# A change to a kernel

A Trainium2 kernel in raw Bass. Each change is traced through the code before it is run; then its result is given, and at the end why.

## The inputs

From the reference program:

~~~python
kernel_name = 'mk_gps_d1_gnn_r8_9b27e5'
~~~

The reference program's inputs, by name, type and shape:

~~~text
x: float32 [12500, 256]
src: int32 [200000]
dst: int32 [200000]
edge_type_8: int32 [200000]
edge_weight: float32 [200000]
L0_gnn_weight: float32 [8, 256, 256]
L0_gnn_root: float32 [256, 256]
L0_gnn_bias: float32 [256]
L0_mix_wq: float32 [256, 256]
L0_mix_bq: float32 [256]
L0_mix_wk: float32 [256, 256]
L0_mix_bk: float32 [256]
L0_mix_wv: float32 [256, 256]
L0_mix_bv: float32 [256]
L0_mix_wo: float32 [256, 256]
L0_mix_bo: float32 [256]
L0_ffn_router_w1: float32 [256, 128]
L0_ffn_router_b1: float32 [128]
L0_ffn_router_w2: float32 [128, 6]
L0_ffn_router_b2: float32 [6]
L0_ffn_expert_w1: float32 [6, 256, 256]
L0_ffn_expert_b1: float32 [6, 256]
L0_ffn_expert_w2: float32 [6, 256, 256]
L0_ffn_expert_b2: float32 [6, 256]
L0_ffn_expert_w3: float32 [6, 256, 256]
L0_ffn_expert_b3: float32 [6, 256]
~~~

## The kernel

This version passes the check below. Parts that the changes do not touch are left out, as marked.

~~~python
import concourse.bass as bass
from concourse import mybir
from concourse.alu_op_type import AluOpType as ALU
from contextlib import ExitStack
F32 = mybir.dt.float32
F32R = mybir.dt.float32r
I32 = mybir.dt.int32
ACT = mybir.ActivationFunctionType
AX = mybir.AxisListType
N, C, E, REL = 12500, 256, 200000, 8
HEADS, EXPERTS = 8, 6
P = 128
KC = C // P
NT = P
SUB = 4
NS = SUB * NT
SUPER = -(-N // NS)
TILES_N = -(-N // NT)
LAST_T = TILES_N - SUB * (SUPER - 1)
LAST_W = LAST_T * NT
LAST_ROWS = N - (TILES_N - 1) * NT
# ... lines 22 to 26 left out
TROWS = SUB * SUPER
ROWS, LIN = 125, 1600
PART = LIN // 4
# ... lines 30 to 34 left out
PAD = (RANGE + 1) * P
NOWHERE = 1.0e9
PLAIN = 4
# ... lines 38 to 45 stand in the diff
DEN_EPS = 1e-6
def gps_layer(nc, x, src, dst, etype, ew, g_w, g_root, g_b, wq, bq, wk, bk, wv, bv, wo, bo,
              r_w1, r_b1, r_w2, r_b2, e_w1, e_b1, e_w2, e_b2, e_w3, e_b3, out):
    assert BLOCKS >= REAL_BLOCKS and E == ROWS * LIN and LAST_T == 2
    y_tab = nc.dram_tensor("y_tab", [N * REL, C], F32).ap()
    xt_tab = nc.dram_tensor("xt_tab", [SUPER, P, 2 * KC * NS], F32).ap()
    seg_tab = nc.dram_tensor("seg_tab", [E], F32).ap()
    etab = nc.dram_tensor("etab", [E + PAD, 3], F32).ap()
    x_tab = nc.dram_tensor("x_tab", [TILES_N * NT, C], F32).ap()
    dpad = nc.dram_tensor("dpad", [-(-E // P), P], I32).ap()
    def tiles_of(s):
        return SUB if s < SUPER - 1 else LAST_T
    whole = ExitStack()
    with whole:
        def sbuf(scope, name, shape, dt=F32):
            return scope.enter_context(nc.sbuf_tensor(name, shape, dt))
        def psum(scope, name, shape=(P, 512)):
            return scope.enter_context(nc.psum_tensor(name, list(shape), F32))
        def sem(name):
            return whole.enter_context(nc.semaphore(name))
        ident = sbuf(whole, "ident", [P, P])
        head_mask = sbuf(whole, "head_mask", [P, P])
        iota_w = sbuf(whole, "iota_w", [P, P])
        eps_ln = sbuf(whole, "eps_ln", [P, 1])
        BQ, RB1, EB1, EB2, NB = 0, 2, 3, 15, 27
        bias_t = sbuf(whole, "bias_t", [P, 32])
        lo_row = sbuf(whole, "lo_row", [1, TROWS], I32)
        more_row = sbuf(whole, "more_row", [1, TROWS], I32)
# ... lines 74 to 80 stand in the diff
        with ExitStack() as px:
            wkv_lo = sbuf(px, "wkv_lo", [P, KC, 2 * C], F32R)
        eq = sbuf(whole, "eq", [P, KC, NS])
        pa = ExitStack()
        with pa:
# ... lines 86 to 93 left out
            std = sbuf(pa, "std", [P, SUB])
            rstd = sbuf(pa, "rstd", [P, SUB])
# ... lines 96 to 107 stand in the diff
            LAST = BLOCKS - 3 * P
            FULL = E // BE - 3 * P
# ... lines 110 to 113 left out
            scan_f, scan_b, acc_e = (flat[0:ROWS, i * LIN:(i + 1) * LIN] for i in range(3))
            lin_d = sbuf(pa, "lin_d", [P, LIN], I32)
            lin_t = sbuf(pa, "lin_t", [P, LIN], I32)
            lin_w = sbuf(pa, "lin_w", [P, LIN])
# ... lines 118 to 142 left out
            lin3 = sbuf(pa, "lin3", [P, LIN, 3])
            wkv_raw = lin3[:, :, :].rearrange("p k c -> p (k c)")[:, 0:KC * 2 * C].rearrange("p (k n) -> p k n", k=KC)
            lin3_i = lin3[:, :, :].bitcast(I32)
# ... lines 146 to 152 left out
            flag_row = sbuf(pa, "flag_row", [1, 1], I32)
# ... lines 154 to 160 stand in the diff
            xb_set = sem("xb_set")
            xt_out = [sem(f"xt_out{i}") for i in range(2)]
# ... lines 163 to 170 stand in the diff
                sem(n) for n in ("wkv_in", "wr_in", "small_in", "bkv_in", "rows_in_e", "lin_in"))
            pads_set, ident_set, consts_set, misc_full, misc_free = (
                sem(n) for n in ("pads_set", "ident_set", "consts_set", "misc_full", "misc_free"))
            eps_set, bgo_in = (sem(n) for n in ("eps_set", "bgo_in"))
# ... lines 175 to 188 stand in the diff
            def _(sp):
                def load(s):
                    if s < SUPER - 1:
# ... lines 192 to 194 left out
                    r0 = (TILES_N - 1) * NT
                    sp.dma_start(xs[:, s % 2, 0, :], x[r0 - NT:r0, :]).then_inc(x_in[s % 2], 16)
                    sp.dma_start(xs[0:LAST_ROWS, s % 2, 1, :], x[r0:N, :]).then_inc(x_in[s % 2], 16)
# ... lines 198 to 221 left out
                def edge_loads(u):
# ... lines 223 to 233 left out
                    if u == 8:
# ... lines 235 to 241 stand in the diff
                    if t == 1:
                        store_x(s)
                    if t == 2 and s + 2 < SUPER:
# ... lines 245 to 248 left out
                    edge_loads(u)
# ... lines 250 to 260 stand in the diff
                                 yst[0:rows, u % 2, :, :].rearrange("p r c -> p (r c)")).then_inc(y_out[u % 2], 16)
                for i in range(2):
# ... lines 263 to 269 stand in the diff
                    act.dma_start(wr_raw[:, 0, 4 * h:4 * h + 4, :], g_w[4 * h:4 * h + 4, 0:P, :].rearrange("r p n -> p r n")
                                  ).then_inc(wr_in, 16)
                for i, w in enumerate((wk, wv)):
# ... lines 273 to 285 left out
                def high(s):
# ... lines 287 to 289 left out
                    W = tiles_of(s) * NT
# ... lines 291 to 305 left out
                act.activation(wkv_hi[:, :, :], wkv_raw[:, :, :], ACT.Copy).then_inc(wkv_hi_set, 1)
                for u in range(TILES_N):
                    s, t = u // SUB, u % SUB
                    h = u % 2
                    more = s + 1 < SUPER
                    if more and t == SUB - 1:
                        high(s + 1)
                    for b in range(YB):
                        act.wait_ge(y_mm, YB * u + b + 1)
                        if b == 0 and u < 2:
                            act.wait_ge(w_split, YB)
                        if b == 0 and u >= 2:
                            act.wait_ge(y_out[h], 16 * (u // 2))
# ... lines 319 to 330 stand in the diff
                            normalise(s + 1)
            @block.gpsimd
            def _(pool):
# ... lines 334 to 369 left out
                pool.wait_ge(flag_set, 1)
# ... lines 371 to 373 left out
                with pool.If(disorder > 0):
                    uses = pool.alloc_register("brute_uses")
                    pool.reg_mov(uses, 1)
                    with pool.Fori(0, ROWS) as j:
                        used = pool.snap(uses, min_val=1, max_val=ROWS)
                        pool.wait_ge(brute_used, used)
# ... lines 380 to 385 stand in the diff
                    full = 16 * (s // 2 + 1 + (s == SUPER - 1))
# ... lines 387 to 403 left out
                def low(s):
                    W = tiles_of(s) * NT
# ... lines 406 to 414 left out
                def relation(r):
# ... lines 416 to 426 stand in the diff
                def by_tile(n, dest, c):
                    nb = P if c < 3 else LAST
                    turned(n, dest[:, c * BE:c * BE + nb * BT].rearrange("p (b q) -> p q b", q=BT),
                           misc[:, :].rearrange("p (q b) -> p q b", q=BT)[:, :, 0:nb])
# ... lines 431 to 518 left out
                def borders():
                    dve.wait_ge(misc_full, M_ENDS + 1)
                    dve.tensor_copy(edge_r[:, :, 0:ROWS],
                                    misc[0:REL, :].rearrange("p (a b) -> p a b", a=4)[:, :, 0:ROWS]).then_inc(misc_free, 1)
# ... lines 523 to 551 left out
                def count_all_pairs():
                    disorder = dve.value_load(flag_row[0:1, 0:1], min_val=0, max_val=1 << 24)
                    with dve.If(disorder > 0):
# ... lines 555 to 558 left out
                        with dve.Fori(0, ROWS):
                            arrived = dve.snap(loads, min_val=16, max_val=16 * ROWS)
                            dve.wait_ge(brute_in, arrived)
# ... lines 562 to 570 left out
                            dve.sem_inc(brute_used, 1)
                def edges(u):
                    if u == 1:
                        dve.wait_ge(misc_full, M_BIAS + 1)
                        dve.tensor_copy(bias_t[:, 0:NB], misc[:, 0:NB]).then_inc(misc_free, 1)
# ... lines 576 to 643 left out
                    if u == 30:
# ... lines 645 to 647 left out
                        dve.tensor_copy(more_row[:, :], misc[0:1, P:P + TROWS]).then_inc(misc_free, 1)
# ... lines 649 to 652 left out
                    if u == 53:
                        dve.wait_ge(misc_full, M_WORST + 1)
                        dve.tensor_tensor(worst[0:1, 2:3], worst[0:1, 1:2], misc[0:1, 0:1], ALU.add).then_inc(misc_free, 1)
                        dve.drain()
                        dve.tensor_copy(flag_row[:, :], worst[0:1, 2:3]).then_inc(flag_set, 1)
# ... lines 658 to 663 left out
                    if u == 56 + 2 * REL:
                        dve.sem_inc(brute_used, 1)
# ... lines 666 to 670 left out
                    if 75 <= u < 79:
                        part = slice((u - 75) * PART, (u - 74) * PART)
                        dve.reciprocal(scan_f[:, part], acc_e[:, part])
                        dve.drain()
# ... lines 675 to 682 stand in the diff
                low(0)
                for r in range(1, YB):
                    relation(r)
                dve.wait_ge(wkv_hi_set, 1)
                dve.tensor_tensor(wkv_lo[:, :, :], wkv_raw[:, :, :], wkv_hi[:, :, :].bitcast(F32), ALU.subtract
                                  ).then_inc(wkv_split, 1)
# ... lines 689 to 705 stand in the diff
                        if t == 1:
# ... lines 707 to 711 left out
                    if u == 1:
# ... lines 713 to 721 stand in the diff
                    pe.wait_ge(xn_ready, s + 1)
# ... lines 723 to 728 left out
                def in_parts(out_ap, hi, lo, src_hi, src_lo):
                    parts = [(a(k), b(k)) for k in range(KC) for a, b in ((hi, src_hi), (hi, src_lo), (lo, src_hi))]
# ... lines 731 to 743 stand in the diff
                        pe.transpose(misc[:, 0:NB], bias_rows[0:NB, :], ident[0:NB, 0:NB]).then_inc(misc_full, 1)
                    if 12 <= u < 20:
# ... lines 746 to 751 left out
                        for q in range(BT):
                            last = pe.matmul(misc[:, q * P:q * P + nb], ones[0:nb, :], diag[0:nb, n % 2, q, 0:nb],
# ... lines 754 to 762 left out
                    if u == 50:
                        pe.wait_ge(ends_done, 1)
                        pe.wait_ge(misc_free, M_ENDS)
                        for i in range(4):
                            last = pe.transpose(misc[0:REL, i * P:i * P + ROWS], ends[0:ROWS, i, :], ident[0:ROWS, 0:ROWS])
                        last.then_inc(misc_full, 1)
                    if u == 52:
                        pe.wait_ge(worst_done, 1)
                        pe.wait_ge(misc_free, M_WORST)
                        pe.matmul(misc[0:1, 0:1], worst[0:ROWS, 0:1], one_c[0:ROWS, 0:1], start=True, stop=True
                                  ).then_inc(misc_full, 1)
                    if u == 54:
                        pe.wait_ge(fills_done, 1)
                        pe.wait_ge(misc_free, M_FILL)
                        for i in range(2):
# ... lines 778 to 785 stand in the diff
                    s, t = u // SUB, u % SUB
                    if t == 0:
# ... lines 788 to 800 stand in the diff
                            pe.wait_ge(w_split, b + 1)
                        if n >= 3:
                            pe.wait_ge(y_ev, n - 2)
# ... lines 804 to 815 stand in the diff
            wqr_hi = sbuf(pc, "wqr_hi", [P, 2, KC, C], F32R)
            wqr_lo = sbuf(pc, "wqr_lo", [P, 2, KC, C], F32R)
            rw2_sb = sbuf(pc, "rw2_sb", [P, EXPERTS])
            rb2_sb = sbuf(pc, "rb2_sb", [P, EXPERTS])
# ... lines 820 to 828 stand in the diff
            mv = sbuf(pc, "mv_c", [P, SUB, 2])
# ... lines 830 to 832 left out
            with ExitStack() as px:
                xn = sbuf(px, "xn_c", [P, SUB, C])
            ft_lo = sbuf(pc, "ft_lo", [P, KC, NS], F32R)
            with ExitStack() as px:
                wo_sb = sbuf(px, "wo_sb", [P, KC, C])
                kv_t = sbuf(px, "kv_t", [P, KC, P])
                stage_r = sbuf(px, "stage_r", [P, KC, P])
# ... lines 840 to 842 left out
            with ExitStack() as px:
                xk = sbuf(px, "xk", [P, 2, 2, KC, NS], F32R)
# ... lines 845 to 858 left out
            rw = sbuf(pc, "rw", [P, 2, SUB])
# ... lines 860 to 865 stand in the diff
                xring = sbuf(px, "xring", [P, C])
            row_lo = sbuf(pc, "row_lo", [P, SLOTS, PT, C], F32R)
            xlo = sbuf(pc, "xlo", [P, C], F32R)
            with ExitStack() as px:
                sel = sbuf(px, "sel", [P, BUFS, PT, NT])
            hot_r = sbuf(pc, "hot_r", [P, BUFS, PT, NT], F32R)
            with ExitStack() as px:
                xold = sbuf(px, "xold", [P, C])
                xhi = sbuf(px, "xhi", [P, C], F32R)
# ... lines 875 to 890 left out
            NBANK = 6
            bank = [psum(pc, f"bank{i}") for i in range(NBANK)]
# ... lines 893 to 932 left out
            items_full = sem("items_full")
            emptied = {"act": sem("act_emptied"), "dve": sem("dve_emptied")}
            rden_ready, acc_full, x1_done = (sem(n) for n in ("rden_ready", "acc_full", "x1_done"))
            var_c, std_c, xn_c, d_ready, ex_ready, gap_ready, g2_ready, gate_ready = (
                sem(n) for n in ("var_c", "std_c", "xn_c", "d_ready", "ex_ready", "gap_ready", "g2_ready", "gate_ready"))
            y_ready, y_stored, xc_in, x1_in = (sem(n) for n in ("y_ready", "y_stored", "xc_in", "x1_in"))
            ft_hi_set, h_set, q_set = (sem(n) for n in ("ft_hi_set", "h_set", "q_set"))
            w_in = [sem(f"w{i}_in") for i in range(3)]
            b3_zero, b3_hi_set = (sem(n) for n in ("b3_zero", "b3_hi_set"))
            wqr_in, wqr_hi_set, wqr_split = (sem(n) for n in ("wqr_in", "wqr_hi_set", "wqr_split"))
            xk_in = [sem(f"xk_in{i}") for i in range(2)]
            key_proj, key_z, key_e, key_f, key_sum, kv_set = (
                sem(n) for n in ("key_proj", "key_z", "key_e", "key_f", "key_sum", "kv_set"))
            KEY_SUM, KEY_BANK = 2, 3
            w_hi_set, w_split_c, small_c = (sem(n) for n in ("ew_hi_set", "ew_split", "small_c"))
            sel_ready, hi_ready, lo_ready, portion_used = (
                sem(n) for n in ("sel_ready", "hi_ready", "lo_ready", "portion_used"))
            tab_in = [sem(f"tab_in{i}") for i in range(2)]
            rows_in = [sem(f"rows_in{g}") for g in range(SLOTS)]
            xtab_in, xold_in, xrows_in, xrows_split, xsum_done, xnew_set, xnew_out, base_set, x_tab_done, xsum_free = (
                sem(n) for n in ("xtab_in", "xold_in", "xrows_in", "xrows_split", "xsum_done", "xnew_set", "xnew_out",
# ... lines 954 to 968 left out
            def plain_before(n, p):
                return PLAIN * n + min(p, PLAIN)
            def split_before(n, p):
                return (PARTS - PLAIN) * n + max(p - PLAIN, 0)
            def tiles_of_portion(p):
                t, j = p // len(SIZES), p % len(SIZES)
                return [(t, sum(SIZES[0:j]) + q) for q in range(SIZES[j])]
# ... lines 976 to 981 stand in the diff
                with eng.If(some > 0):
                    with eng.Fori(0, TILES_N) as t:
                        n = eng.snap(t).with_bounds(min_val=0, max_val=TILES_N - 1)
# ... lines 985 to 988 left out
            def _(sp):
# ... lines 990 to 1013 left out
                def load_xk(d):
                    if d >= 2:
                        sp.wait_ge(key_proj, SUB * (d - 1))
                    sp.dma_start(xk[:, d % 2, :, :, :].bitcast(F32).rearrange("p h k n -> p (h k n)"),
                                 xt_tab[d:d + 1, :, :].rearrange("a p n -> (a p) n")).then_inc(xk_in[d % 2], 16)
# ... lines 1019 to 1021 left out
                for i, w in enumerate((wq, g_root)):
                    sp.dma_start(stage_q[:, i, :, :], w.rearrange("(k p) n -> p k n", p=P)).then_inc(wqr_in, 16)
                load_xc(0)
                load_xk(1)
                load_table(1)
# ... lines 1027 to 1035 stand in the diff
                load_xc(1)
                sp.wait_ge(w_split_c, 3)
                sp.wait_ge(x_tab_done, 1)
                load_x1(0)
                for s in range(SUPER - 2):
# ... lines 1041 to 1046 left out
                sp.wait_ge(*done(SUPER - 2, LOOP, "w3", (0, 1)))
# ... lines 1048 to 1051 left out
                sp.wait_ge(y_ready, SUPER)
                sp.dma_start(out[r0 - NT:r0, :], y[:, 0, :]).then_inc(y_stored, 16)
                sp.dma_start(out[r0:N, :], y[0:LAST_ROWS, 1, :]).then_inc(y_stored, 16)
                sp.wait_ge(y_stored, 16 * (SUPER + 2))
            @block.gpsimd
            def _(pool):
# ... lines 1058 to 1069 left out
                def leftover(n, i):
# ... lines 1071 to 1073 left out
                    pool.dma_start(xtab[:, :], etab[bass.ds(edge, P), :]).then_inc(xtab_in, 16)
# ... lines 1075 to 1098 left out
            def _(act):
# ... lines 1100 to 1104 left out
                def queries(i, plan):
                    for m in range(KC):
                        b = take(i, plan, "q", m)
                        act.activation(eq[:, m, :], b[:, 0:NS], ACT.Exp, bias=bias_t[:, BQ + m:BQ + m + 1])
                        act.activation(b[:, 0:NS], b[:, 0:NS], ACT.Relu, bias=bias_t[:, BQ + m:BQ + m + 1]).then_inc(q_set, 1)
# ... lines 1110 to 1119 left out
                def iteration(i, plan):
                    T = tiles(plan)
                    W = T * NT
                    more = plan is LOOP
                    def hidden(kind, e, m):
# ... lines 1125 to 1128 left out
                        act.activation(b[:, 0:W], b[:, 0:W], ACT.Relu, bias=bias).then_inc(h_set, 1)
# ... lines 1130 to 1133 left out
                    for k in range(KC):
                        act.wait_ge(items_full, full(i, plan, "ft", k))
                        act.activation(ft_hi[:, k, 0:W], bank[plan["ft", k][0]][:, 0:W], ACT.Copy).then_inc(ft_hi_set, 1)
# ... lines 1137 to 1141 left out
                    act.activation(ex[:, 0:T, :], lg[:, 0:T, :], ACT.Exp).then_inc(ex_ready, 1)
                    for e in range(EXPERTS):
# ... lines 1144 to 1148 left out
                        if e == 0:
                            act.wait_ge(gap_ready, i + 1)
                            act.activation(rw[:, 1, 0:T], gap[:, 0:T], ACT.Exp).then_inc(g2_ready, 1)
# ... lines 1152 to 1162 left out
                act.activation(wqr_hi[:, :, :, :], stage_q, ACT.Copy).then_inc(wqr_hi_set, 1)
                act.wait_ge(small_c, 96)
                act.activation(b3_sb[:, :], b3_raw[:, :], ACT.Copy).then_inc(b3_hi_set, 1)
                def key_parts(v):
# ... lines 1167 to 1190 stand in the diff
                        j = WEIGHTS_AT.index(p)
# ... lines 1192 to 1195 left out
                for s in range(SUPER - 1):
                    iteration(s, LOOP)
                iteration(SUPER - 1, LAST_ONE)
            @block.vector
            def _(dve):
# ... lines 1201 to 1205 left out
                def leftover(n, i):
# ... lines 1207 to 1219 left out
                    dve.tensor_tensor(xold[:, :], bank[0][:, 0:C], xold[:, :], ALU.add).then_inc(xnew_set, 1)
# ... lines 1221 to 1350 left out
                def sums_and_statistics(i, T):
                    dve.wait_ge(x1_in, 32 * (i + 1) if i < SUPER - 1 else 32 * i + 16)
# ... lines 1353 to 1371 left out
                def iteration(i, plan):
                    T = tiles(plan)
                    W = T * NT
# ... lines 1375 to 1396 left out
                    for e in range(EXPERTS):
# ... lines 1398 to 1438 left out
                        if more and e == EXPERTS - 3:
                            if i + 2 < SUPER:
                                tables(i + 2)
                        if e == EXPERTS - 1:
                            dve.drain()
# ... lines 1444 to 1461 stand in the diff
                                                 kv_part[:, k * (P + 1) + P:(k + 1) * (P + 1)], None, ALU.mult)
                    last.then_inc(kv_set, 1)
# ... lines 1464 to 1490 stand in the diff
                        dve.wait_ge(w_hi_set, j + 1)
# ... lines 1492 to 1499 left out
                for s in range(SUPER - 1):
# ... lines 1501 to 1503 left out
            def _(pe):
# ... lines 1505 to 1508 left out
                def leftover(n, i):
# ... lines 1510 to 1513 left out
                    pe.matmul(bank[0][:, 0:C], xsel[:, :], xlo[:, :], start=False, stop=True).then_inc(xsum_done, 1)
# ... lines 1515 to 1526 left out
                def in_parts(out_ap, hi, lo, src_hi, src_lo, more=False, begin=True):
                    parts = [(a(k), b(k)) for k in range(KC) for a, b in ((hi, src_hi), (hi, src_lo), (lo, src_hi))]
                    for i, (a, b) in enumerate(parts):
                        last = pe.matmul(out_ap, a, b, start=(begin and i == 0), stop=(not more and i == len(parts) - 1),
                                         skip_group_check=more)
                    return last
# ... lines 1533 to 1538 left out
                def root(i, plan):
                    for t in range(SUB):
                        if plan is LOOP and t % 2 == 0:
                            pe.wait_ge(x1_done, 2 * i + t // 2 + 1)
                        nodes = slice(t * NT, (t + 1) * NT)
# ... lines 1544 to 1570 left out
                def aggregate(n, p):
                    if p >= parts(n):
                        return
                    if p < PLAIN:
                        pe.wait_ge(sel_ready, plain_before(n, p) + 1)
                        pe.wait_ge(rows_in[p % SLOTS], 16 * gathers(n, p))
                        for q, (t, k) in enumerate(tiles_of_portion(p)):
                            last = pe.matmul(sums(t), sel[:, p % BUFS, q, :], ring[:, p % SLOTS, q, :], start=False, stop=False,
                                             skip_group_check=True)
                    else:
                        pe.wait_ge(lo_ready, split_before(n, p) + 1)
                        for q, (t, k) in enumerate(tiles_of_portion(p)):
                            for half in (row_hi[:, p % BUFS, q, :], row_lo[:, p % SLOTS, q, :]):
                                last = pe.matmul(sums(t), hot_r[:, p % BUFS, q, :], half, start=False, stop=False,
                                                 skip_group_check=True)
# ... lines 1586 to 1594 left out
                def iteration(i, plan):
                    more = plan is LOOP
                    T = tiles(plan)
                    W = T * NT
                    features = (lambda k: ft_hi[:, k, 0:W]), (lambda k: ft_lo[:, k, 0:W])
# ... lines 1600 to 1631 left out
                    for e in range(EXPERTS):
# ... lines 1633 to 1649 left out
                        for h in range(T // 2):
                            b = give(i, plan, "w3", (e, h))
                            for t in (2 * h, 2 * h + 1):
                                nodes = slice(t * NT, (t + 1) * NT)
                                last = in_parts(b[:, (t % 2) * C:(t % 2 + 1) * C],
                                                lambda k: h2_hi[:, k, nodes], lambda k: h2_lo[:, k, nodes],
                                                lambda k: w_hi[2][:, e, k, :], lambda k: w_lo[2][:, e, k, :])
                            filled(last)
                        if e == 1:
                            pe.wait_ge(*done(i, plan, "gt", 0))
                            for h in range(T // 2):
                                b = give(i, plan, "b3", h)
                                for t in (2 * h, 2 * h + 1):
                                    last = pe.matmul(b[:, (t % 2) * C:(t % 2 + 1) * C],
                                                     gate_t[:, t * NT:(t + 1) * NT], b3_sb[:, :],
# ... lines 1665 to 1705 stand in the diff
                        for k in range(KC):
# ... lines 1707 to 1715 stand in the diff
                pe.wait_ge(w_split_c, 3)
                for eng in ("act", "dve"):
                    pe.wait_ge(emptied[eng], nth[eng])
                for s in range(SUPER - 1):
                    iteration(s, LOOP)
                iteration(SUPER - 1, LAST_ONE)
# ... lines 1722 to 1741 left out
~~~

## The check

Each version is built for the chip and then run in the instruction-level simulator with its race detector on. The run must end, and the outputs must be finite and agree with the reference within bounds. A version can fail by a data race, a semaphore race, a deadlock, NaN or inf, wrong values, a read of memory that it has not written, or a refusal by the build. The simulator fills memory that was never written with NaN and refuses most reads of bytes that still belong to an earlier tile. The race detector takes semaphore waits and drains, with what follows from them, as order. Queue order serves between TensorE's matmuls and transposes, except in the row-tile case below; on another engine it does not order a compute instruction's write after an earlier compute instruction's read, whatever the distance. It also counts as data races, when nothing orders them, two engines on one PSUM bank and 32-partition quadrant, reads included; two matmuls from different row tiles of one tiling mode into one bank and quadrant; and two Pool instructions in which different Q7 cores both read or both write the same 16 partitions, the cores being counted from each operand's start partition. A wait on an engine's compute instruction covers its earlier compute instructions. Most reads of SBUF or PSUM bytes last written under another tensor's name are refused, padding included.

## Change 1, to the kernel above

~~~diff
--- before.py
+++ after.py
@@ -38,8 +38,8 @@
 GROWS, GH = 96, 32
 AHEAD_W3 = {0: (3,), 1: (4,), 2: (5, 6), 3: (7, 8), 4: (9, 10), 5: (11,)}
 SPLIT_AT = {0: (4,), 1: (5, 6), 2: (7, 8), 3: (9, 10), 4: (11,)}
-LATER = 9
-FROM = LATER * SUB
+KEYED = 9
+KEY_BUFS = 3
 WEIGHTS_AT = (2, 5, 9)
 YB = 4
 LN_EPS = 1e-5
@@ -74,7 +74,6 @@
         any_row = sbuf(whole, "any_row", [1, 1], I32)
         kv_bd = sbuf(whole, "kv_bd", [P, KC, P])
         ksum_h = sbuf(whole, "ksum_h", [P, KC, HEADS // KC])
-        kv_part = sbuf(whole, "kv_part", [P, KC * (P + 1)])
         kw_sb = sbuf(whole, "kw_sb", [P, KC, C])
         bkv_sb = kw_sb[:, :, :].rearrange("p k n -> p (k n)")
         wkv_hi = sbuf(whole, "wkv_hi", [P, KC, 2 * C], F32R)
@@ -96,12 +95,6 @@
             nmr = sbuf(pa, "nmr", [P, SUB])
             xn = sbuf(pa, "xn", [P, SUB, C])
             xhl = sbuf(pa, "xhl", [P, 2, 2, KC, NS], F32R)
-            zk = sbuf(pa, "zk", [P, 2, C])
-            vx = sbuf(pa, "vx", [P, 2, KC, P + 1])
-            ek = sbuf(pa, "ek", [P, 2, C])
-            rk = sbuf(pa, "rk", [P, 2, C])
-            kf = sbuf(pa, "kf", [P, 2, C])
-            zero = sbuf(pa, "zero", [P, 2 * (P + 1)])
             yst = sbuf(pa, "yst", [P, 2, REL, C])
             wr_raw = yst[:, :, :, :].rearrange("p a r c -> p (a r c)").rearrange("p (k r c) -> p k r c", k=KC, r=REL)
             BC = 4
@@ -154,7 +147,7 @@
             one_c = sbuf(pa, "one_c", [P, 1])
             key = sbuf(pa, "key", [P, 1])
             tb = [psum(pa, f"tb{k}") for k in range(KC)]
-            pproj, pkv, misc = (psum(pa, n) for n in ("pproj", "pkv", "misc"))
+            misc = psum(pa, "misc")
             yb = [psum(pa, f"yb{i}") for i in range(3)]
             x_in = [sem(f"x_in{i}") for i in range(2)]
             x_out = [sem(f"x_out{i}") for i in range(2)]
@@ -163,8 +156,6 @@
             y_out = [sem(f"y_out{i}") for i in range(2)]
             var_ready, std_ready, nmr_ready, xn_ready, tr_done, hi_set, lo_set = (
                 sem(n) for n in ("var_ready", "std_ready", "nmr_ready", "xn_ready", "tr_done", "hi_set", "lo_set"))
-            proj_done, z_done, e_done, kf_done, kv_acc, kv_zero = (
-                sem(n) for n in ("proj_done", "z_done", "e_done", "kf_done", "kv_acc", "kv_zero"))
             y_mm, y_ev, w_hi_set, w_split = (sem(n) for n in ("y_mm", "y_ev", "w_hi_set", "w_split"))
             wkv_hi_set, wkv_split = (sem(n) for n in ("wkv_hi_set", "wkv_split"))
             wkv_in, wr_in, small_in, bkv_in, rows_in_e, lin_in = (
@@ -175,14 +166,15 @@
             vmm_done, row_ready, ends_done, worst_done, fills_done, seg_set, seg_out, acc_done = (
                 sem(n) for n in ("vmm_done", "row_ready", "ends_done", "worst_done", "fills_done",
                                  "seg_set", "seg_out", "acc_done"))
-            flag_set, brute_used, brute_in, coef_set, etab_out = (
-                sem(n) for n in ("flag_set", "brute_used", "brute_in", "coef_set", "etab_out"))
+            flag_set, brute_used, brute_in, coef_set, etab_out, coef_out = (
+                sem(n) for n in ("flag_set", "brute_used", "brute_in", "coef_set", "etab_out", "coef_out"))
             dpad_out, tile_set, two_in, pad3_set = (sem(n) for n in ("dpad_out", "tile_set", "two_in", "pad3_set"))
             flat_n = 3 * P * BE
             def by_block(a):
                 return a[0:flat_n].rearrange("(c p k) -> p c k", p=P, k=BE)
             def by_row(a):
                 return a.rearrange("(p k) -> p k", k=LIN)
+            ETAB_AT, ETAB_ROWS = 80, 32
             M_BIAS, M_VMM, M_ROW, M_ENDS, M_WORST, M_FILL = 0, 1, 9, 10, 11, 12
             block = pa.enter_context(nc.Block())
             @block.sync
@@ -235,7 +227,6 @@
                         sp.wait_ge(pad3_set, 2)
                         sp.dma_start(etab[E:E + PAD, :].rearrange("(p k) c -> p (k c)", p=P),
                                      pad3[:, :, :].rearrange("p k c -> p (k c)")).then_inc(etab_out, 16)
-                ETAB_AT, ETAB_ROWS = 80, 32
                 store_xt(0)
                 for u in range(TILES_N):
                     s, t = u // SUB, u % SUB
@@ -250,11 +241,6 @@
                     if u == 67:
                         sp.wait_ge(seg_set, 1)
                         sp.dma_start(by_row(seg_tab), seg[0:ROWS, :]).then_inc(seg_out, 16)
-                    if ETAB_AT <= u < ETAB_AT + 4:
-                        sp.wait_ge(coef_set, 1)
-                        p0, p1 = (u - ETAB_AT) * ETAB_ROWS, min((u - ETAB_AT + 1) * ETAB_ROWS, ROWS)
-                        sp.dma_start(etab[p0 * LIN:p1 * LIN, :].rearrange("(p k) c -> p (k c)", k=LIN),
-                                     lin3[p0:p1, :, :].rearrange("p k c -> p (k c)")).then_inc(etab_out, 16)
                     sp.wait_ge(y_ev, YB * (u + 1))
                     rows = NT if u < TILES_N - 1 else LAST_ROWS
                     sp.dma_start(y_tab.rearrange("(n r) c -> n (r c)", r=REL)[u * NT:u * NT + rows, :],
@@ -263,7 +249,8 @@
                     sp.wait_ge(y_out[i], 16 * ((TILES_N + 1 - i) // 2))
                     sp.wait_ge(xt_out[i], 16 * ((SUPER + 1 - i) // 2))
                     sp.wait_ge(x_out[i], 16 * ((SUPER + 1 - i) // 2))
-                sp.wait_ge(etab_out, 16 * 5)
+                sp.wait_ge(etab_out, 16)
+                sp.wait_ge(coef_out, 16 * 4)
             @block.scalar
             def _(act):
                 for h in range(2):
@@ -319,12 +306,6 @@
                         act.activation(yst[:, h, 2 * b:2 * b + 2, :],
                                        yb[(YB * u + b) % 3][:, :].rearrange("p (r n) -> p r n", r=2),
                                        ACT.Copy).then_inc(y_ev, 1)
-                        if b == 0 and u >= FROM:
-                            act.wait_ge(z_done, u - FROM + 1)
-                            if u >= FROM + 2:
-                                act.wait_ge(kf_done, u - FROM - 1)
-                            act.activation(ek[:, h, :], zk[:, h, :], ACT.Exp)
-                            act.activation(rk[:, h, :], zk[:, h, :], ACT.Relu).then_inc(e_done, 1)
                         if more and b == 1 and t == 0:
                             root_of_variance(s + 1)
                         if more and b == 2 and t == 1:
@@ -380,6 +361,12 @@
                         pool.reg_add(uses, uses, 1)
                         pool.dma_start(scan_f, seg_tab[bass.ds(j * LIN, LIN)].rearrange("(a n) -> a n", a=1)
                                        .to_broadcast([ROWS, LIN])).then_inc(brute_in, 16)
+                pool.wait_ge(coef_set, 1)
+                for i in range(4):
+                    pool.wait_ge(y_ev, YB * (ETAB_AT + 3 * i))
+                    p0, p1 = i * ETAB_ROWS, min((i + 1) * ETAB_ROWS, ROWS)
+                    pool.dma_start(etab[p0 * LIN:p1 * LIN, :].rearrange("(p k) c -> p (k c)", k=LIN),
+                                   lin3[p0:p1, :, :].rearrange("p k c -> p (k c)")).then_inc(coef_out, 16)
             @block.vector
             def _(dve):
                 def statistics(s):
@@ -416,11 +403,6 @@
                     two = (slice(None), slice(None), slice(2 * r, 2 * r + 2), slice(None))
                     dve.wait_ge(w_hi_set, r + 1)
                     dve.tensor_tensor(wr_lo[two], wr_raw[two], wr_hi[two].bitcast(F32), ALU.subtract).then_inc(w_split, 1)
-                def features(u):
-                    h = u % 2
-                    dve.wait_ge(e_done, u - FROM + 1)
-                    dve.scalar_tensor_tensor(out=kf[:, h, :], in0=ek[:, h, :], scalar=1.0, in1=rk[:, h, :],
-                                             op0=ALU.min, op1=ALU.add).then_inc(kf_done, 1)
                 def turned(n, out_ap, in_ap):
                     dve.wait_ge(misc_full, n + 1)
                     dve.tensor_copy(out_ap, in_ap).then_inc(misc_free, 1)
@@ -675,8 +657,6 @@
                         last = dve.tensor_tensor(lin3[0:ROWS, part, 2], lin_w[0:ROWS, part], scan_f[:, part], ALU.mult)
                         if u == 78:
                             last.then_inc(coef_set, 1)
-                dve.memset(vx[:, :, :, :], 1.0)
-                dve.memset(zero[:, :], 0.0).then_inc(kv_zero, 1)
                 statistics(0)
                 scales(0)
                 relation(0)
@@ -689,17 +669,6 @@
                 dve.wait_ge(bkv_in, 32)
                 for u in range(TILES_N):
                     s, t = u // SUB, u % SUB
-                    h = u % 2
-                    if u >= FROM:
-                        dve.wait_ge(proj_done, u - FROM + 1)
-                        if u >= FROM + 2:
-                            dve.wait_ge(kv_acc, u - FROM - 1)
-                        dve.tensor_tensor(zk[:, h, :], pproj[:, 0:C], bkv_sb[:, 0:C], ALU.add)
-                        dve.tensor_tensor(vx[:, h, :, 0:P], pproj[:, C:2 * C].rearrange("p (k n) -> p k n", k=KC),
-                                          bkv_sb[:, C:2 * C].rearrange("p (k n) -> p k n", k=KC), ALU.add
-                                          ).then_inc(z_done, 1)
-                    if u > FROM:
-                        features(u - 1)
                     if s + 1 < SUPER:
                         if t == 0:
                             statistics(s + 1)
@@ -713,9 +682,6 @@
                         with_bias(0)
                     if t == 2 and s + 1 < SUPER:
                         with_bias(s + 1)
-                features(TILES_N - 1)
-                dve.wait_ge(kv_acc, TILES_N - FROM)
-                dve.tensor_copy(kv_part[:, :], pkv[:, 0:KC * (P + 1)])
             @block.tensor
             def _(pe):
                 def turn(s):
@@ -731,13 +697,6 @@
                     for i, (a, b) in enumerate(parts):
                         last = pe.matmul(out_ap, a, b, start=(i == 0), stop=(i == len(parts) - 1))
                     return last
-                def kv_sum(u):
-                    n = NT if u < TILES_N - 1 else LAST_ROWS
-                    pe.wait_ge(kf_done, u - FROM + 1)
-                    for k in range(KC):
-                        last = pe.matmul(pkv[:, k * (P + 1):(k + 1) * (P + 1)], kf[0:n, u % 2, k * P:(k + 1) * P],
-                                         vx[0:n, u % 2, k, :], start=False, stop=True, skip_group_check=True)
-                    last.then_inc(kv_acc, 1)
                 def edges(u):
                     if u == 0:
                         pe.wait_ge(small_in, 16 * 4)
@@ -778,8 +737,6 @@
                             last = pe.transpose(misc[0:ROWS, i * REL:(i + 1) * REL], edge_r[:, 2 + i, 0:ROWS],
                                                 ident[0:REL, 0:REL])
                         last.then_inc(misc_full, 1)
-                pe.wait_ge(kv_zero, 1)
-                pe.matmul(pkv[:, 0:2 * (P + 1)], zero[:, 0:P], zero[:, :], start=True, stop=True)
                 pe.wait_ge(ident_set, 2)
                 turn(0)
                 for u in range(TILES_N):
@@ -788,13 +745,6 @@
                         pe.wait_ge(lo_set, KC * (s + 1))
                     nodes = slice(t * NT, (t + 1) * NT)
                     node_hi, node_lo = (lambda k: xhl[:, s % 2, 0, k, nodes]), (lambda k: xhl[:, s % 2, 1, k, nodes])
-                    if u == FROM:
-                        pe.wait_ge(wkv_split, 1)
-                    if u >= FROM:
-                        if u > FROM:
-                            pe.wait_ge(z_done, u - FROM)
-                        in_parts(pproj[:, :], node_hi, node_lo, lambda k: wkv_hi[:, k, :], lambda k: wkv_lo[:, k, :]
-                                 ).then_inc(proj_done, 1)
                     for b in range(YB):
                         n = YB * u + b
                         if u == 0:
@@ -804,12 +754,9 @@
                         pair = slice(2 * b, 2 * b + 2)
                         in_parts(yb[n % 3][:, :], node_hi, node_lo, lambda k: wr_hi[:, k, pair, :],
                                  lambda k: wr_lo[:, k, pair, :]).then_inc(y_mm, 1)
-                    if u > FROM:
-                        kv_sum(u - 1)
                     if t == 2 and s + 1 < SUPER:
                         turn(s + 1)
                     edges(u)
-                kv_sum(TILES_N - 1)
         pc = ExitStack()
         with pc:
             xc = sbuf(pc, "xc", [P, 2, KC, NS], F32R)
@@ -820,9 +767,8 @@
             b3_raw = sbuf(pc, "b3_raw", [GROWS, C])
             b3_sb = sbuf(pc, "b3_sb", [GROWS, C], F32R)
             with ExitStack() as px:
-                zv = sbuf(px, "zv", [P, 2, 2 * KC, P + 1])
-                ek = sbuf(px, "ek_c", [P, 2, C])
-                kf = sbuf(px, "kf_c", [P, 2, C])
+                zv = sbuf(px, "zv", [P, KEY_BUFS, 2 * KC, P + 1])
+                ek = sbuf(px, "ek_c", [P, KEY_BUFS, C])
             rh = sbuf(pc, "rh_c", [P, NS])
             qf = sbuf(pc, "qf", [P, KC, NS])
             stats = sbuf(pc, "stats_c", [P, SUB, 6])
@@ -860,6 +806,8 @@
             hot = sbuf(pc, "hot", [P, 2, SUB, 8])
             gate = sbuf(pc, "gate", [P, SUB, 8])
             gate3 = sbuf(pc, "gate3", [P, SUB, GROWS], F32R)
+            with ExitStack() as px:
+                kf = sbuf(px, "kf_c", [P, 2, C])
             gate_t = sbuf(pc, "gate_t", [GROWS, NS], F32R)
             with ExitStack() as px:
                 ring = sbuf(px, "ring", [P, SLOTS, PT, C])
@@ -976,6 +924,8 @@
             def gathers(n, p):
                 a_group, b_group = ([SIZES[i % len(SIZES)] for i in range(p % SLOTS, end, SLOTS)] for end in (PARTS, p + 1))
                 return n * sum(a_group) + sum(b_group)
+            def keys_of(p):
+                return range(-(-TILES_N * p // KEYED), -(-TILES_N * (p + 1) // KEYED)) if p < KEYED else range(0)
             block = pc.enter_context(nc.Block())
             def leftovers(eng, body):
                 some = eng.value_load(any_row[0:1, 0:1], min_val=0, max_val=TILES)
@@ -1027,9 +977,9 @@
                 load_w(0, e_w1, 0)
                 sp.dma_start(stage_r[:, :, :], r_w1.rearrange("(k p) n -> p k n", p=P)).then_inc(w_in[0], 16)
                 load_w(1, e_w2, 1)
-                for d in range(2, LATER):
+                for d in range(2, SUPER):
                     load_xk(d)
-                    if d == 5:
+                    if d == 10:
                         sp.wait_ge(w_split_c, 1)
                         load_w(2, e_w3, 0)
                 sp.wait_ge(items_full, full(-1, FIRST, "q", 1))
@@ -1167,24 +1117,24 @@
                     act.wait_ge(key_z, v + 1)
                     if v >= 2:
                         act.wait_ge(key_sum, v - 1)
-                    z = zv[:, v % 2, 0:KC, 0:P]
-                    act.activation(ek[:, v % 2, :].rearrange("p (k n) -> p k n", k=KC), z, ACT.Exp)
+                    z = zv[:, v % KEY_BUFS, 0:KC, 0:P]
+                    act.activation(ek[:, v % KEY_BUFS, :].rearrange("p (k n) -> p k n", k=KC), z, ACT.Exp)
                     act.activation(kf[:, v % 2, :].rearrange("p (k n) -> p k n", k=KC), z, ACT.Relu).then_inc(key_e, 1)
                 for p in range(PARTS):
-                    if p < LATER:
-                        for j in range(SUB):
-                            key_parts(SUB * p + j)
-                            if p > PLAIN and j == 1:
+                    if p < KEYED:
+                        for j, v in enumerate(keys_of(p)):
+                            key_parts(v)
+                            if p > PLAIN and j == 2:
                                 high(0, p - 1)
                     else:
-                        if p == LATER:
+                        if p == KEYED:
                             high(0, p - 1)
                         high(0, p)
-                    if p == LATER:
+                    if p == KEYED:
                         queries(-1, FIRST)
                         b = take(-1, FIRST, "kvt", 0)
                         gone(act.activation(kv_t[:, :, :], b[:, 0:KC * P].rearrange("p (k n) -> p k n", k=KC), ACT.Copy))
-                    if p == LATER + 1:
+                    if p == KEYED + 1:
                         b = take(-1, FIRST, "kw", 0)
                         gone(act.activation(kw_sb[:, :, :], b[:, :].rearrange("p (k n) -> p k n", k=KC), ACT.Copy))
                     if p in WEIGHTS_AT:
@@ -1444,18 +1394,17 @@
                             dve.sem_inc(y_ready, 1)
                 def key_value(v):
                     dve.wait_ge(key_proj, v + 1)
-                    if v >= 2:
-                        dve.wait_ge(key_sum, v - 1)
-                    dve.tensor_tensor(zv[:, v % 2, :, 0:P], bank[KEY_BANK + v % 2][:, :].rearrange("p (k n) -> p k n", k=2 * KC),
+                    if v >= KEY_BUFS:
+                        dve.wait_ge(key_sum, v - KEY_BUFS + 1)
+                    dve.tensor_tensor(zv[:, v % KEY_BUFS, :, 0:P], bank[KEY_BANK + v % KEY_BUFS][:, :].rearrange("p (k n) -> p k n", k=2 * KC),
                                       bkv_sb[:, :].rearrange("p (k n) -> p k n", k=2 * KC), ALU.add).then_inc(key_z, 1)
                 def key_features(v):
                     dve.wait_ge(key_e, v + 1)
-                    dve.scalar_tensor_tensor(out=kf[:, v % 2, :], in0=ek[:, v % 2, :], scalar=1.0, in1=kf[:, v % 2, :],
+                    dve.scalar_tensor_tensor(out=kf[:, v % 2, :], in0=ek[:, v % KEY_BUFS, :], scalar=1.0, in1=kf[:, v % 2, :],
                                              op0=ALU.min, op1=ALU.add).then_inc(key_f, 1)
                 def key_sums():
-                    dve.wait_ge(key_sum, FROM)
-                    dve.tensor_tensor(kv_part[:, :], bank[KEY_SUM][:, 0:KC * (P + 1)], kv_part[:, :], ALU.add)
-                    dve.drain()
+                    dve.wait_ge(key_sum, TILES_N)
+                    kv_part = bank[KEY_SUM]
                     for k in range(KC):
                         dve.tensor_tensor(kv_bd[:, k, :], kv_part[:, k * (P + 1):k * (P + 1) + P], head_mask[:, :], ALU.mult)
                         last = dve.tensor_scalar(ksum_h[:, k, :], head_mask[:, ::C // HEADS],
@@ -1464,27 +1413,27 @@
                 dve.memset(zv[:, :, :, :], 1.0)
                 tables(0)
                 for p in range(PARTS):
-                    if p < LATER:
-                        for j in range(SUB):
-                            key_value(SUB * p + j)
-                            if SUB * p + j:
-                                key_features(SUB * p + j - 1)
+                    if p < KEYED:
+                        for j, v in enumerate(keys_of(p)):
+                            key_value(v)
+                            if v:
+                                key_features(v - 1)
                             if p and j == 0:
                                 (weighted if p - 1 < PLAIN else one_hot)(0, p - 1)
-                            if p > PLAIN and j == 2:
+                            if p > PLAIN and j == 4:
                                 low_rows(0, p - 1)
                     else:
-                        if p == LATER:
+                        if p == KEYED:
                             prepare(0, p - 1)
                         prepare(0, p)
-                    if p == LATER - 1:
-                        key_features(FROM - 1)
+                    if p == KEYED - 1:
+                        key_features(TILES_N - 1)
                         key_sums()
-                    if p == LATER:
+                    if p == KEYED:
                         query_features(-1, FIRST)
-                    if p == LATER + 1:
+                    if p == KEYED + 1:
                         denominators(-1, FIRST)
-                    if p == LATER + 2:
+                    if p == KEYED + 2:
                         attention(-1, FIRST)
                     if p in WEIGHTS_AT:
                         j = WEIGHTS_AT.index(p)
@@ -1665,41 +1614,43 @@
                                                      start=True, stop=True)
                                 filled(last)
                 def key_product(v):
-                    if v >= 2:
-                        pe.wait_ge(key_z, v - 1)
+                    if v >= KEY_BUFS:
+                        pe.wait_ge(key_z, v - KEY_BUFS + 1)
                     d, nodes = v // SUB, slice(v % SUB * NT, (v % SUB + 1) * NT)
-                    in_parts(bank[KEY_BANK + v % 2][:, :], lambda k: xk[:, d % 2, 0, k, nodes], lambda k: xk[:, d % 2, 1, k, nodes],
+                    in_parts(bank[KEY_BANK + v % KEY_BUFS][:, :], lambda k: xk[:, d % 2, 0, k, nodes], lambda k: xk[:, d % 2, 1, k, nodes],
                              lambda k: wkv_hi[:, k, :], lambda k: wkv_lo[:, k, :]).then_inc(key_proj, 1)
                 def key_sum_of(v):
+                    n = NT if v < TILES_N - 1 else LAST_ROWS
                     pe.wait_ge(key_f, v + 1)
                     for k in range(KC):
-                        last = pe.matmul(bank[KEY_SUM][:, k * (P + 1):(k + 1) * (P + 1)], kf[:, v % 2, k * P:(k + 1) * P],
-                                         zv[:, v % 2, KC + k, :], start=(v == 0 and k == 0), stop=True, skip_group_check=True)
+                        last = pe.matmul(bank[KEY_SUM][:, k * (P + 1):(k + 1) * (P + 1)],
+                                         kf[0:n, v % 2, k * P:(k + 1) * P], zv[0:n, v % KEY_BUFS, KC + k, :],
+                                         start=(v == 0 and k == 0), stop=True, skip_group_check=True)
                     last.then_inc(key_sum, 1)
                 for p in range(PARTS):
-                    if p < LATER:
-                        pe.wait_ge(xk_in[p % 2], 16 * (p // 2 + 1))
-                        for v in range(SUB * p, SUB * (p + 1)):
-                            key_product(v)
-                            if v >= 2:
-                                key_sum_of(v - 2)
-                    if p == LATER - 1:
-                        key_sum_of(FROM - 2)
-                        key_sum_of(FROM - 1)
+                    for v in keys_of(p):
+                        if v % SUB == 0:
+                            pe.wait_ge(xk_in[v // SUB % 2], 16 * (v // SUB // 2 + 1))
+                        key_product(v)
+                        if v >= 2:
+                            key_sum_of(v - 2)
+                    if p == KEYED - 1:
+                        key_sum_of(TILES_N - 2)
+                        key_sum_of(TILES_N - 1)
                     if p == 0:
                         pe.wait_ge(wqr_split, 1)
                         pe.wait_ge(xc_in, 16)
                         root(-1, FIRST)
-                    if 0 < p <= LATER:
+                    if 0 < p <= KEYED:
                         aggregate(0, p - 1)
-                    if p == LATER:
+                    if p == KEYED:
                         queries(-1, FIRST)
                         b = give(-1, FIRST, "kvt", 0)
                         pe.wait_ge(kv_set, 1)
                         for k in range(KC):
                             last = pe.transpose(b[:, k * P:(k + 1) * P], kv_bd[:, k, :], ident[:, :])
                         filled(last)
-                    if p == LATER + 1:
+                    if p == KEYED + 1:
                         b = give(-1, FIRST, "kw", 0)
                         pe.wait_ge(small_c, 96)
                         pe.wait_ge(*done(-1, FIRST, "kvt", 0))
@@ -1707,9 +1658,9 @@
                             last = pe.matmul(b[:, k * C:(k + 1) * C], kv_t[:, k, :], wo_sb[:, k, :], start=True, stop=True)
                         filled(last)
                         denominators(-1, FIRST)
-                    if p == LATER + 2:
+                    if p == KEYED + 2:
                         spread(-1, FIRST)
-                    if p >= LATER:
+                    if p >= KEYED:
                         aggregate(0, p)
                 pe.wait_ge(*done(-1, FIRST, "kw", 0))
                 close_sum(-1, FIRST)
~~~

### Trace

1. Hunks in order.
- Constants: `LATER`/`FROM` go; `KEYED = 9` and `KEY_BUFS = 3` come.
- First block: `kv_part`, `zk`, `vx`, `ek`, `rk`, `kf`, `zero`, PSUM `pproj`/`pkv` and six semaphores go. All key/value work but the loads and the weight split leaves that block.
- The etab store moves from SP (`etab_out`) to Pool (`coef_out`).
- Second block: `zv` and `ek` get three slots. `kf` moves into a scope in front of `gate_t`.
- `keys_of(p)` is added. `load_xk` runs to `SUPER`, with the third weight load at d == 10.
- Act, DVE and PE key loops use `keys_of`, banks `KEY_BANK + v % 3` and `key_sum` up to `TILES_N`. `key_sums` reads PSUM bank 2 directly.

2. Numbers. `TILES_N` is 98, `SUPER` 25, `LAST_T` 2 and `LAST_ROWS` 84. `keys_of` bounds are 0, 11, 22, 33, 44, 55, 66, 77, 88, 98, so each tile occurs once and the last portion has 10. Both `j == 2` and `j == 4` occur in every portion.

3. Removed waits in the first block. PE waited on `kv_zero`, `wkv_split`, `z_done` and `kf_done`; Act on `z_done` and `kf_done`; DVE on `proj_done`, `kv_acc` and `e_done`. Does the second block still see `wkv_lo`? DVE writes it before its tile loop. PE later does `pe.wait_ge(misc_free, M_ENDS)`, met by later DVE instructions, and a wait covers that engine's earlier ones. `wkv_hi` was awaited by DVE through `wkv_hi_set` before that. `dve.wait_ge(bkv_in, 32)` stays for `bkv_sb`. For u below 36 the y work already ran without the removed waits other than `kv_zero`, and `y_mm`, `y_ev`, `y_out` and `lo_set` remain.

4. Etab store. Pool waits `coef_set` 1, then `y_ev` 320, 332, 344, 356, against a final 392. The old SP store at u = 80 had also passed `y_ev` 320, so Act's progress is covered equally. Slices are 32, 32, 32 and 29 partitions. SP waits `etab_out` 16 for the pad and `coef_out` 64 for these, so the two kinds do not share a count. SP waits on Pool for these stores only after its loop, so Act and DVE can reach these values. The writers of the other two `lin3` columns are among left-out lines.

5. PSUM slots. Product v writes bank 3 + v % 3, so 3, 4, 5, within `NBANK = 6`. For v >= 3 PE waits `key_z` v − 2, meaning DVE has read bank v − 3. v = 3 needs 1; v = 97 needs 95. Could another user hold bank 5? The printed plan items begin at p == KEYED, after `key_sum_of(97)` waits `key_f` 98, which covers every DVE read of these banks.

6. SBUF slots. DVE writes `zv[v % 3]` after `key_sum` >= v − 2, so sum v − 3 has finished. That sum waited `key_f`, which waited `key_e`, so Act's read of that slot is over too. Act writes `ek[v % 3]` and `kf[v % 2]` after `key_sum` >= v − 1: sum v − 2 has read `kf`, and features v − 3 have read `ek`. `KEY_BUFS` does not apply to `kf`, and all printed indices for it are `v % 2`.

7. Cycle? Take v = 50. PE product 50 needs `key_z` 48; sum 48 then needs `key_f` 49. DVE produces that after `key_value(49)`, which needs product 49 and sum 46. Act's `key_parts(48)` needs sum 46. Every need points back. The tail sums 96 and 97 match `key_features(97)` at p == 8.

8. Portions. PE's `aggregate(0, p-1)` follows all keys of p; DVE makes its operands at j == 0 and j == 4 of p. Act's `high` at j == 2 follows `key_parts`, whose `key_z` DVE has raised by j == 2, before `low_rows` at j == 4. That order holds.

9. Loads. `load_xk(d)` waits `key_proj` 4(d − 1), the end of products of d − 2 in the same slot; d = 24 waits 92. PE waits `xk_in[d % 2]` at the first tile of each d, so counts of two flights do not mix. Portion 0 now needs d = 2 (tiles 8 to 10), issued after the first two weight loads. No wait is printed between them; the helper bodies are left out. At d == 10 `key_proj` 36 is reached in portion 3, and `w_split_c` 1 comes at p == 2, which needs tiles to 32, hence d = 8: already loaded.

10. Does d = 24 read unwritten bytes? It takes a whole row of `xt_tab`, and tiles 96 and 97 use only the first two quarters. The store's extent lies in left-out lines. Rows past 84 of tile 97 are excluded by `kf[0:n]` and `zv[0:n]`.

11. Overlays. `zv` is 3 × 4 × 129 × 4 = 6192 B and `ek` 3072, total 9264. Behind the same start lie `rh` 2048, `qf` 4096, `stats` 96, `mv` 32 and `ft_lo` 4096, at least 10368 even without the left-out ones. So `wo_sb`, loaded early, starts beyond. `rh` and `qf` are first used from p == KEYED, after `key_sum` 98. `kf` is 2048 B, exactly `gate_t`'s size, and `gate_t` is first used in the iterations. Whether `xk` (16384 B) ends before `kf` depends on left-out tensors. `wkv_lo` shares with `eq`, written by Act after a PE item queued behind all products.

12. `KEY_SUM`. Only v = 0, k = 0 starts, clearing the bank's bits on all quadrants; k = 1 overwrites its own columns first, as the Trainium skill's PSUM page allows for disjoint columns. K = 84 still starts at partition 0.

13. `kv_part = bank[KEY_SUM]`. Each `tensor_tensor` has one PSUM tensor input; `tensor_scalar` takes an fp32 [P, 1] PSUM scalar. The PSUM page says pointer scalars do not count against one PSUM input. The dropped drain guarded an SBUF result that no longer exists. Could PE write bank 2 during the reads? At p == KEYED `aggregate(0, 8)` waits `lo_ready`, raised by `prepare(0, 8)`, queued on DVE behind `key_sums`; `kvt` also waits `kv_set`.

14. Weighing. No fault follows from the printed lines. The riskiest new access is DVE's direct read of bank 2, closed by `dve.wait_ge(key_sum, TILES_N)` before and `lo_ready`/`kv_set` after. Residual risk lies in the overlay of `kf` with `xk` and the helper waits ahead of `load_xk(2)`. The forecast is a pass.

Verdict before the run: it passes the check (chance of passing: 79 in 100).

### Result

The version passed the check. It also gave the right result on a Trainium2 chip.

## Why change 1 passed

A near version read memory that it had not written, or went out of bounds:

~~~text
RuntimeError: Attempt to read data for sbuf tensor wo_sb (id: 86) accessed memory that's potentially conflicting with
  - kf_c (line 61, 
~~~

From that version to this one:

~~~diff
--- before.py
+++ after.py
@@ -770,5 +770,4 @@
                 zv = sbuf(px, "zv", [P, KEY_BUFS, 2 * KC, P + 1])
                 ek = sbuf(px, "ek_c", [P, KEY_BUFS, C])
-                kf = sbuf(px, "kf_c", [P, KEY_BUFS, C])
             rh = sbuf(pc, "rh_c", [P, NS])
             qf = sbuf(pc, "qf", [P, KC, NS])
@@ -808,4 +807,6 @@
             gate = sbuf(pc, "gate", [P, SUB, 8])
             gate3 = sbuf(pc, "gate3", [P, SUB, GROWS], F32R)
+            with ExitStack() as px:
+                kf = sbuf(px, "kf_c", [P, 2, C])
             gate_t = sbuf(pc, "gate_t", [GROWS, NS], F32R)
             with ExitStack() as px:
@@ -1115,9 +1116,9 @@
                 def key_parts(v):
                     act.wait_ge(key_z, v + 1)
-                    if v >= KEY_BUFS:
-                        act.wait_ge(key_sum, v - KEY_BUFS + 1)
+                    if v >= 2:
+                        act.wait_ge(key_sum, v - 1)
                     z = zv[:, v % KEY_BUFS, 0:KC, 0:P]
                     act.activation(ek[:, v % KEY_BUFS, :].rearrange("p (k n) -> p k n", k=KC), z, ACT.Exp)
-                    act.activation(kf[:, v % KEY_BUFS, :].rearrange("p (k n) -> p k n", k=KC), z, ACT.Relu).then_inc(key_e, 1)
+                    act.activation(kf[:, v % 2, :].rearrange("p (k n) -> p k n", k=KC), z, ACT.Relu).then_inc(key_e, 1)
                 for p in range(PARTS):
                     if p < KEYED:
@@ -1400,6 +1401,5 @@
                 def key_features(v):
                     dve.wait_ge(key_e, v + 1)
-                    dve.scalar_tensor_tensor(out=kf[:, v % KEY_BUFS, :], in0=ek[:, v % KEY_BUFS, :], scalar=1.0,
-                                             in1=kf[:, v % KEY_BUFS, :],
+                    dve.scalar_tensor_tensor(out=kf[:, v % 2, :], in0=ek[:, v % KEY_BUFS, :], scalar=1.0, in1=kf[:, v % 2, :],
                                              op0=ALU.min, op1=ALU.add).then_inc(key_f, 1)
                 def key_sums():
@@ -1625,5 +1625,5 @@
                     for k in range(KC):
                         last = pe.matmul(bank[KEY_SUM][:, k * (P + 1):(k + 1) * (P + 1)],
-                                         kf[0:n, v % KEY_BUFS, k * P:(k + 1) * P], zv[0:n, v % KEY_BUFS, KC + k, :],
+                                         kf[0:n, v % 2, k * P:(k + 1) * P], zv[0:n, v % KEY_BUFS, KC + k, :],
                                          start=(v == 0 and k == 0), stop=True, skip_group_check=True)
                     last.then_inc(key_sum, 1)
~~~

The place most easily broken is where the second block's key scratch lies. `zv`, `ek` and `kf` sit in inner `ExitStack` scopes, so later tensors reuse their bytes, while Act and DVE write them for all 98 tiles.

The near version kept `kf` beside `zv` and `ek` with three slots: 6192 + 3072 + 3072 = 12336 B per partition. The message names the pair: a read of `wo_sb` met bytes of `kf_c`. `wo_sb` (2 × 256 × 4 = 2048 B) stands behind `rh`, `qf`, `stats`, `mv` and `ft_lo` and is read for the "kw" product at `p == KEYED + 1`. Its load is not printed; likely it lands before the key loop writes `kf_c`.

Here that scope holds 6192 + 3072 = 9264 B. The printed tensors in front of `wo_sb` already take 2048 + 4096 + 96 + 32 + 4096 = 10368 B, so it starts beyond. `kf = sbuf(px, "kf_c", [P, 2, C])` takes 2048 B, exactly the size of `gate_t`, whose only printed use is in the iterations. With two slots the wait becomes `if v >= 2: act.wait_ge(key_sum, v - 1)`, so sum v − 2 has read the slot.

The deciding rule, that most reads of bytes last written under another tensor's name are refused, comes from the message and the stated check.

The trace in hindsight. The forecast was right. Step 11 decided it: 9264 B against at least 10368 B before `wo_sb`, and `kf` the exact size of `gate_t`; both sums recount. Step 6 has the matching two-slot waits. Steps 4, 9, 10 and 11 rested partly on left-out lines: the other `lin3` columns, the load helpers, the extent stored to `xt_tab`, and the tensors between `ft_lo` and `kf`. The pass settles, for the simulator, that these orders, the placing of `kf` with respect to `xk` and the direct DVE reads of bank 2 hold; the chip's right result was shown by its own run.

To carry over. When scratch in a reused SBUF scope gains slots or lives longer, add its bytes and check which later tensors start inside that span and whether they are loaded before the scratch's last write; a changed slot count means checking the reuse waits too.
